# Moving where the Pool engine gates the final-layer bias inside the attention and output-projection schedule

A Trainium2 kernel in raw Bass, reviewed for correctness before it was run.

## The reference

~~~python
import numpy as np
import jax
import jax.numpy as jnp
def _softmax(x, axis=-1):
    return jax.nn.softmax(x, axis=axis)
def _gelu(x):
    return jax.nn.gelu(x, approximate=True)
def _silu(x):
    return jax.nn.silu(x)
def _sigmoid(x):
    return jax.nn.sigmoid(x)
def _layernorm(x, axis=-1, eps=1e-05):
    m = jnp.mean(x, axis=axis, keepdims=True)
    v = jnp.var(x, axis=axis, keepdims=True)
    return (x - m) / jnp.sqrt(v + eps)
def _scatter_add(tgt, idx, src, axis=0):
    return tgt.at[idx].add(src)
def _segment_sum(src, seg, n):
    return jax.ops.segment_sum(src, seg, n)
kernel_name = 'mk_flamingo_gated_d2_seqx_r8_498774'
def setup_inputs(seed: int=0):
    np.random.seed(seed)
    _w = jnp.asarray
    def _rec_inputs():
        import jax
        import jax.numpy as jnp
        _rk = jax.random.key(seed)
        x = 0.0001212 + 1 * jax.random.normal(jax.random.fold_in(_rk, 1), (8, 128, 512), jnp.float32)
        _lenS = 128 - jax.random.randint(jax.random.fold_in(_rk, 7), (8,), 0, max(1, 128 // 4) + 1, jnp.int32)
        _lenS2 = 128 - jax.random.randint(jax.random.fold_in(_rk, 8), (8,), 0, max(1, 128 // 4) + 1, jnp.int32)
        _ctx_4096P = jax.random.normal(jax.random.fold_in(_rk, 11), (8, 16, 512), jnp.float32)
        _ctx_4096c = jax.random.dirichlet(jax.random.fold_in(_rk, 511), 0.3 * jnp.ones((16,), jnp.float32), (8, 128))
        _ctx_4096t = jnp.einsum('bsk,bkd->bsd', _ctx_4096c, _ctx_4096P)
        _ctx_4096t = _ctx_4096t * jax.lax.rsqrt(jnp.mean(jnp.square(_ctx_4096t)) + 1e-12) * 0.953939
        ctx_4096 = -0.000125008 + 0.999885 * (_ctx_4096t + 0.3 * jax.random.normal(jax.random.fold_in(_rk, 611), (8, 128, 512), jnp.float32))
        _validS = jnp.arange(128)[None, :] < _lenS[:, None]
        _validS2 = jnp.arange(128)[None, :] < _lenS2[:, None]
        _causal = jnp.tril(jnp.ones((128, 128), dtype=bool))
        mask_BxSxS2_ff1 = jnp.where(jnp.ones((8, 128, 128), dtype=bool), 1.0, 0.0).astype(jnp.float32)
        _g = jax.random.normal(jax.random.fold_in(_rk, 9001), (2, 2), jnp.float32)
        _g = jnp.sign(_g) * jnp.maximum(jnp.abs(_g), 1.0) + (_g == 0) * 1.0
        g_xattn = _g[0]
        g_ffn = _g[1]
        return (x, ctx_4096, mask_BxSxS2_ff1, g_xattn, g_ffn)
    x, ctx_4096, mask_BxSxS2_ff1, g_xattn, g_ffn = _rec_inputs()
    def _L0_xattn_setup():
        import jax, jax.numpy as jnp
        import numpy as np
        N, C, S = (16, 64, 512)
        rng = jax.random.key(seed)
        k1, k2, k3 = jax.random.split(rng, 3)
        return {'key': jax.random.normal(k1, (N, C, S), dtype=jnp.float32), 'value': jax.random.normal(k2, (N, C, S), dtype=jnp.float32), 'query': jax.random.normal(k3, (N, C, S), dtype=jnp.float32)}
    _L0_xattn_all = _L0_xattn_setup()
    _L0_xattn_in = {k: v for k, v in _L0_xattn_all.items() if k in ()}
    del _L0_xattn_all
    def _L0_ffn_setup():
        import jax, jax.numpy as jnp
        import numpy as np
        BLOCK = 32
        EMAX = 2
        def _quant_elem(x, mbits):
            emin = 0.0
            max_norm = (2.0 - 2.0 ** (-mbits)) * 2.0 ** EMAX
            ax = jnp.abs(x)
            e = jnp.floor(jnp.log2(jnp.maximum(ax, 2.0 ** (-30))))
            e = jnp.maximum(e, emin)
            step = jnp.exp2(e - mbits)
            q = jnp.round(x / step) * step
            return jnp.clip(q, -max_norm, max_norm)
        def _mx_quant(x, mbits):
            s = x.shape
            xb = x.reshape(s[:-1] + (s[-1] // BLOCK, BLOCK))
            amax = jnp.max(jnp.abs(xb), axis=-1, keepdims=True)
            shared_exp = jnp.floor(jnp.log2(jnp.where(amax > 0, amax, 1.0))) - EMAX
            scale = jnp.exp2(shared_exp)
            q = _quant_elem(xb / scale, mbits) * scale
            return q.reshape(s)
        def _mx_linear(x, w):
            xq = _mx_quant(x, 3)
            wq = _mx_quant(w, 1)
            return jnp.matmul(xq, wq.T)
        key = jax.random.key(seed)
        k1, k2, k3, k4 = jax.random.split(key, 4)
        B, L, H, I = (2, 256, 512, 1376)
        return {'x': jax.random.normal(k1, (B, L, H), dtype=jnp.float32), 'w_gate': jax.random.normal(k2, (I, H), dtype=jnp.float32) * 0.02, 'w_up': jax.random.normal(k3, (I, H), dtype=jnp.float32) * 0.02, 'w_down': jax.random.normal(k4, (H, I), dtype=jnp.float32) * 0.02}
    _L0_ffn_all = _L0_ffn_setup()
    _L0_ffn_in = {k: v for k, v in _L0_ffn_all.items() if k in ('w_gate', 'w_up', 'w_down')}
    del _L0_ffn_all
    def _L1_xattn_setup():
        import jax, jax.numpy as jnp
        import numpy as np
        N_Q_HEADS = 32
        N_KV_HEADS = 8
        D_MODEL = 512
        D_K = 128
        D_V = 128
        ROPE_BASE = 10000.0
        def _rope(x):
            d = x.shape[-1]
            s = x.shape[2]
            inv_freq = 1.0 / ROPE_BASE ** (jnp.arange(0, d, 2, dtype=jnp.float32) / d)
            ang = jnp.arange(s, dtype=jnp.float32)[:, None] * inv_freq[None, :]
            cos = jnp.concatenate([jnp.cos(ang), jnp.cos(ang)], axis=-1)[None, None]
            sin = jnp.concatenate([jnp.sin(ang), jnp.sin(ang)], axis=-1)[None, None]
            x1, x2 = (x[..., :d // 2], x[..., d // 2:])
            rot = jnp.concatenate([-x2, x1], axis=-1)
            return x * cos + rot * sin
        key = jax.random.key(seed)
        ks = jax.random.split(key, 8)
        bs, s = (2, 128)
        inp = {'query': jax.random.normal(ks[0], (bs, s, D_MODEL), dtype=jnp.float32), 'key': jax.random.normal(ks[1], (bs, s, D_MODEL), dtype=jnp.float32), 'value': jax.random.normal(ks[2], (bs, s, D_MODEL), dtype=jnp.float32), 'mask': jnp.ones((bs, s, s), dtype=jnp.float32), 'wq': jax.random.normal(ks[3], (D_MODEL, N_Q_HEADS * D_K), dtype=jnp.float32) * 0.02, 'wk': jax.random.normal(ks[4], (D_MODEL, N_KV_HEADS * D_K), dtype=jnp.float32) * 0.02, 'wv': jax.random.normal(ks[5], (D_MODEL, N_KV_HEADS * D_V), dtype=jnp.float32) * 0.02, 'wo': jax.random.normal(ks[6], (N_Q_HEADS * D_V, D_MODEL), dtype=jnp.float32) * 0.02}
        return inp
    _L1_xattn_all = _L1_xattn_setup()
    _L1_xattn_in = {k: v for k, v in _L1_xattn_all.items() if k in ('wq', 'wk', 'wv', 'wo')}
    del _L1_xattn_all
    def _L1_ffn_setup():
        import jax, jax.numpy as jnp
        import numpy as np
        def sparsemax(z):
            E = z.shape[-1]
            z_sorted = -jnp.sort(-z, axis=-1)
            z_cum = jnp.cumsum(z_sorted, axis=-1)
            k = jnp.arange(1, E + 1, dtype=z.dtype)
            support = 1.0 + k * z_sorted > z_cum
            k_z = jnp.sum(support, axis=-1, keepdims=True)
            tau_sum = jnp.take_along_axis(z_cum, k_z.astype(jnp.int32) - 1, axis=-1)
            tau = (tau_sum - 1.0) / k_z.astype(z.dtype)
            return jnp.maximum(z - tau, 0.0)
        key = jax.random.key(seed)
        ks = jax.random.split(key, 6)
        B, S, D_IN, D_OUT, E, R = (8, 256, 512, 512, 8, 16)
        x = jax.random.normal(ks[0], (B, S, D_IN), dtype=jnp.float32)
        W_base = jax.random.normal(ks[1], (D_OUT, D_IN), dtype=jnp.float32) * D_IN ** (-0.5)
        b_base = jax.random.normal(ks[2], (D_OUT,), dtype=jnp.float32) * 0.01
        W_router = jax.random.normal(ks[3], (E, D_IN), dtype=jnp.float32) * D_IN ** (-0.5)
        b_router = jnp.zeros((E,), dtype=jnp.float32)
        lora_A = jax.random.normal(ks[4], (E, D_IN, R), dtype=jnp.float32) * D_IN ** (-0.5)
        lora_B = jnp.zeros((E, R, D_OUT), dtype=jnp.float32)
        return {'x': x, 'W_base': W_base, 'b_base': b_base, 'W_router': W_router, 'b_router': b_router, 'lora_A': lora_A, 'lora_B': lora_B}
    _L1_ffn_all = _L1_ffn_setup()
    _L1_ffn_in = {k: v for k, v in _L1_ffn_all.items() if k in ('W_base', 'b_base', 'W_router', 'b_router', 'lora_A', 'lora_B')}
    del _L1_ffn_all
    return {'x': x, 'ctx_4096': ctx_4096, 'mask_BxSxS2_ff1': mask_BxSxS2_ff1, 'g_xattn': g_xattn, 'g_ffn': g_ffn, 'L0_ffn_w_gate': _L0_ffn_in['w_gate'], 'L0_ffn_w_up': _L0_ffn_in['w_up'], 'L0_ffn_w_down': _L0_ffn_in['w_down'], 'L1_xattn_wq': _L1_xattn_in['wq'], 'L1_xattn_wk': _L1_xattn_in['wk'], 'L1_xattn_wv': _L1_xattn_in['wv'], 'L1_xattn_wo': _L1_xattn_in['wo'], 'L1_ffn_W_base': _L1_ffn_in['W_base'], 'L1_ffn_b_base': _L1_ffn_in['b_base'], 'L1_ffn_W_router': _L1_ffn_in['W_router'], 'L1_ffn_b_router': _L1_ffn_in['b_router'], 'L1_ffn_lora_A': _L1_ffn_in['lora_A'], 'L1_ffn_lora_B': _L1_ffn_in['lora_B']}
def reference(x, ctx_4096, mask_BxSxS2_ff1, g_xattn, g_ffn, L0_ffn_w_gate, L0_ffn_w_up, L0_ffn_w_down, L1_xattn_wq, L1_xattn_wk, L1_xattn_wv, L1_xattn_wo, L1_ffn_W_base, L1_ffn_b_base, L1_ffn_W_router, L1_ffn_b_router, L1_ffn_lora_A, L1_ffn_lora_B):
    import jax
    import jax.numpy as jnp
    def _L0_xattn_ref(key, value, query):
        import jax, jax.numpy as jnp
        import numpy as np
        N, C, S = (16, 64, 512)
        KC = key.shape[1]
        sim = jnp.einsum('ncs,nds->ncd', key, query) * KC ** (-0.5)
        sim = jax.nn.softmax(sim, axis=1)
        context = jnp.einsum('ncd,nds->ncs', sim, value)
        return context
    def _L0_ffn_ref(x, w_gate, w_up, w_down):
        import jax, jax.numpy as jnp
        import numpy as np
        BLOCK = 32
        EMAX = 2
        def _quant_elem(x, mbits):
            emin = 0.0
            max_norm = (2.0 - 2.0 ** (-mbits)) * 2.0 ** EMAX
            ax = jnp.abs(x)
            e = jnp.floor(jnp.log2(jnp.maximum(ax, 2.0 ** (-30))))
            e = jnp.maximum(e, emin)
            step = jnp.exp2(e - mbits)
            q = jnp.round(x / step) * step
            return jnp.clip(q, -max_norm, max_norm)
        def _mx_quant(x, mbits):
            s = x.shape
            xb = x.reshape(s[:-1] + (s[-1] // BLOCK, BLOCK))
            amax = jnp.max(jnp.abs(xb), axis=-1, keepdims=True)
            shared_exp = jnp.floor(jnp.log2(jnp.where(amax > 0, amax, 1.0))) - EMAX
            scale = jnp.exp2(shared_exp)
            q = _quant_elem(xb / scale, mbits) * scale
            return q.reshape(s)
        def _mx_linear(x, w):
            xq = _mx_quant(x, 3)
            wq = _mx_quant(w, 1)
            return jnp.matmul(xq, wq.T)
        gate = _mx_linear(x, w_gate)
        up = _mx_linear(x, w_up)
        inter = jax.nn.silu(gate) * up
        return _mx_linear(inter, w_down)
    def _L1_xattn_ref(query, key, value, mask, wq, wk, wv, wo):
        import jax, jax.numpy as jnp
        import numpy as np
        N_Q_HEADS = 32
        N_KV_HEADS = 8
        D_MODEL = 512
        D_K = 128
        D_V = 128
        ROPE_BASE = 10000.0
        def _rope(x):
            d = x.shape[-1]
            s = x.shape[2]
            inv_freq = 1.0 / ROPE_BASE ** (jnp.arange(0, d, 2, dtype=jnp.float32) / d)
            ang = jnp.arange(s, dtype=jnp.float32)[:, None] * inv_freq[None, :]
            cos = jnp.concatenate([jnp.cos(ang), jnp.cos(ang)], axis=-1)[None, None]
            sin = jnp.concatenate([jnp.sin(ang), jnp.sin(ang)], axis=-1)[None, None]
            x1, x2 = (x[..., :d // 2], x[..., d // 2:])
            rot = jnp.concatenate([-x2, x1], axis=-1)
            return x * cos + rot * sin
        bs, s, _ = query.shape
        g = N_Q_HEADS // N_KV_HEADS
        q = (query @ wq).reshape(bs, s, N_Q_HEADS, D_K).transpose(0, 2, 1, 3)
        k = (key @ wk).reshape(bs, s, N_KV_HEADS, D_K).transpose(0, 2, 1, 3)
        v = (value @ wv).reshape(bs, s, N_KV_HEADS, D_V).transpose(0, 2, 1, 3)
        q = _rope(q)
        k = _rope(k)
        scale = jnp.sqrt(jnp.float32(D_K))
        qg = q.reshape(bs, N_KV_HEADS, g, s, D_K)
        scores = jnp.einsum('bhgqd,bhkd->bhgqk', qg, k) / scale
        masked = jnp.where(mask[:, None, None].astype(bool), scores, -1000000000.0)
        w = jax.nn.softmax(masked, axis=-1)
        out = jnp.einsum('bhgqk,bhkd->bhgqd', w, v)
        out = out.reshape(bs, N_Q_HEADS, s, D_V).transpose(0, 2, 1, 3).reshape(bs, s, N_Q_HEADS * D_V)
        return out @ wo
    def _L1_ffn_ref(x, W_base, b_base, W_router, b_router, lora_A, lora_B):
        import jax, jax.numpy as jnp
        import numpy as np
        def sparsemax(z):
            E = z.shape[-1]
            z_sorted = -jnp.sort(-z, axis=-1)
            z_cum = jnp.cumsum(z_sorted, axis=-1)
            k = jnp.arange(1, E + 1, dtype=z.dtype)
            support = 1.0 + k * z_sorted > z_cum
            k_z = jnp.sum(support, axis=-1, keepdims=True)
            tau_sum = jnp.take_along_axis(z_cum, k_z.astype(jnp.int32) - 1, axis=-1)
            tau = (tau_sum - 1.0) / k_z.astype(z.dtype)
            return jnp.maximum(z - tau, 0.0)
        base_out = jnp.einsum('bsd,od->bso', x, W_base) + b_base
        logits = jnp.einsum('bsd,ed->bse', x, W_router) + b_router
        weights = sparsemax(logits)
        h = jnp.einsum('bsd,edr->bser', x, lora_A)
        expert_out = jnp.einsum('bser,bse,ero->bso', h, weights, lora_B)
        return base_out + expert_out
    x = x + jnp.tanh(g_xattn[0]) * _L0_xattn_ref(ctx_4096, ctx_4096, _layernorm(x, axis=-1))
    x = x + jnp.tanh(g_ffn[0]) * _L0_ffn_ref(_layernorm(x, axis=-1), L0_ffn_w_gate, L0_ffn_w_up, L0_ffn_w_down)
    x = x + jnp.tanh(g_xattn[1]) * _L1_xattn_ref(_layernorm(x, axis=-1), ctx_4096, ctx_4096, mask_BxSxS2_ff1, L1_xattn_wq, L1_xattn_wk, L1_xattn_wv, L1_xattn_wo)
    x = x + jnp.tanh(g_ffn[1]) * _L1_ffn_ref(_layernorm(x, axis=-1), L1_ffn_W_base, L1_ffn_b_base, L1_ffn_W_router, L1_ffn_b_router, L1_ffn_lora_A, L1_ffn_lora_B)
    return x
_drawn_inputs = setup_inputs
def setup_inputs(seed=0):
    import zlib
    import numpy as np
    out = dict(_drawn_inputs(seed))
    spreads = {'g_ffn': (-1.0, 0.2), 'L1_ffn_b_router': (0.0, 0.29), 'L1_ffn_lora_B': (0.0, 0.1)}
    factors = {'L1_xattn_wq': 3.918, 'L1_xattn_wk': 3.899, 'L1_ffn_b_base': 8.0}
    for name, (base, spread) in spreads.items():
        noise = np.random.default_rng([zlib.crc32(name.encode()), seed]).standard_normal(out[name].shape)
        drawn = base * np.exp(spread * noise) if base else spread * noise
        out[name] = jnp.asarray(drawn.astype(out[name].dtype))
    for name, factor in factors.items():
        out[name] = (out[name] * factor).astype(out[name].dtype)
    return out
~~~

## The kernel before

This version deadlocked:

~~~text
DeadlockException: Deadlock detected!
simulate(): machine quiescent with 33 timeline(s) still parked — deadlock:
  core 0 I-3633: parked on SemWait { wait: SyncWait { sync_type: semaphore, id: 197, ant_name: Some("s_wolo"), wait_mode: sem_ge_imm, wait_value: Some(1), wait_reg: None }, receive_overhead_ns: 0 }
  core 0 I-3879: parked on SemWait { wait: SyncWait { sync_type: semaphore, id: 215, ant_name: Some("s_dbias"), wait_mode: sem_ge_imm, wait_value: Some(32), wait_reg: None }, receive_overhead_ns: 35 }
  core 0 I-3881: parked on DeviceAcquire { device: Engine { engine: Pool, component: WAIT_STAGE }, role: OTHER, parts: DeviceParts { mask: 65535, mode: 0 } }
  core 0 I-4185: parked on SemWait { wait: SyncWait { sync_type: semaphore, id: 216, ant_name: Some("s_wbT"), wait_mode: sem_ge_imm, wait_value: Some(3), wait_reg: None }, receive_overhead_ns: 8 }
  core 0 I-4187: parked on DeviceAcquire { device: Engine { engine: Activation, component: WAIT_STAGE }, role: OTHER, parts: DeviceParts { mask: 65535, mode: 0 } }
  core 0 I-4189: parked on DeviceAcquire { device: Engine { engine: Activation, component: WAIT_STAGE }, role: OTHER, parts: DeviceParts { mask: 65535, mode: 0 } }
  core 0 I-4191: parked on DeviceAcquire { device: Engine { engine: Activation, component: WAIT_STAGE }, role: OTHER, parts: DeviceParts { mask: 65535, mode: 0 } }
[cut]
~~~

Parts that the change does not touch are left out, as marked.

~~~python
from contextlib import ExitStack
import concourse.bass as bass
from concourse import mybir
from concourse.alu_op_type import AluOpType as ALU
ACT = mybir.ActivationFunctionType
F32 = mybir.dt.float32
F32R = mybir.dt.float32r
BF16 = mybir.dt.bfloat16
FP8 = mybir.dt.float8e4
I32 = mybir.dt.int32
AX_X = mybir.AxisListType.X
P = 128
B = 8
S = 128
T = B * S
D = 512
C = D // P
HQ, G, DH = 32, 8, 128
R = HQ // G
HALF = T // 2
INTER = 1376
IC = -(-INTER // P)
ILAST = INTER - (IC - 1) * P
BLK = 32
E, RANK = 8, 16
EPS = 1e-5
EXP_BITS = 0x7F800000
TINY = 2.0 ** -100
L0_SCALE = float(S) ** -0.5
L1_SCALE = float(DH) ** -0.5
BIG = 1.5e38
def build(nc, x, ctx_in, mask, g_xattn, g_ffn, w_gate, w_up, w_down, wq, wk, wv, wo,
          W_base, b_base, W_router, b_router, lora_A, lora_B, table, out):
    kt_dram = nc.dram_tensor("kt_scratch", (G, DH, T), F32).ap()
    v_dram = nc.dram_tensor("v_scratch", (B, S, G * DH), F32).ap()
    xf = x
    root = ExitStack()
    with root:
        def sem(name):
            return root.enter_context(nc.semaphore(name))
        def alloc(stack, name, shape, dt):
            return stack.enter_context(nc.sbuf_tensor(name, shape, dt))
        def bank(stack, name, shape, dt):
            return stack.enter_context(nc.psum_tensor(name, shape, dt))
# ... lines 45 to 47 left out
        gates = alloc(root, "gates", [P, 4], F32)
        tg = alloc(root, "tg", [P, 4], F32)
        neg_half = alloc(root, "neg_half", [P, 1], F32)
        x_res = alloc(root, "x_res", [P, B, D], F32)
# ... lines 52 to 89 left out
        def over_seqs(tab_ap):
            return tab_ap.unsqueeze(1).broadcast_to([P, B // 2, S])
        def wq_split_hi(act, w, h):
            act.wait_ge(s_wqraw[h], 4 * (w - h) + 16)
# ... lines 94 to 167 left out
        with ExitStack() as mid:
            wguT = alloc(mid, "wguT", [P, 2, C, INTER], BF16)
            wdT = alloc(mid, "wdT", [P, IC, D], BF16)
            with ExitStack() as st:
# ... lines 172 to 183 left out
                WQ = INTER
# ... lines 185 to 188 left out
                NB = INTER // BLK
# ... lines 190 to 212 left out
                NT = IC + C
                UNITS = 16
                KV0 = 2
                STEPS = UNITS + KV0
# ... lines 217 to 223 left out
                def scale_view(s_ap, t):
                    return s_ap[0:tile_rows(t), 0:blocks_of(t)].unsqueeze(2).broadcast_to([tile_rows(t), blocks_of(t), BLK])
                @blk.sync
                def _(sp):
                    sp.dma_start(tab[:, :, :], table.rearrange("p (a n) -> p a n", a=3)).then_inc(s_tab, 16)
                    sp.dma_start(gates[:, 0:2], g_xattn.rearrange("(a n) -> a n", a=1).broadcast_to([P, 2])).then_inc(s_gates, 16)
                    sp.dma_start(gates[:, 2:4], g_ffn.rearrange("(a n) -> a n", a=1).broadcast_to([P, 2])).then_inc(s_gates, 16)
                    def load_w(t):
                        need(sp, s_wu, t - 2)
# ... lines 233 to 311 left out
                def _(act):
                    act.wait_ge(s_gates, 32)
                    act.activation(tg[:, :], gates[:, :], ACT.Tanh).then_inc(s_tg, 1)
                    act.wait_ge(s_tab, 16)
                    act.activation(ident16[:, :], ident, ACT.Copy).then_inc(s_tg, 1)
# ... lines 317 to 373 left out
                def _(dve):
# ... lines 375 to 437 left out
                    for t in range(STEPS):
# ... lines 439 to 454 left out
                        if 0 <= b3 < B:
                            dve.wait_ge(s_av, b3 + 1)
                            dve.wait_ge(s_tg, 1)
                            dve.scalar_tensor_tensor(x_res[:, b3, :], bo[:, :], tg[:, 0:1], x_res[:, b3, :],
                                                     ALU.mult, ALU.add).then_inc(s_res, 1)
                        if t < NT:
# ... lines 461 to 559 left out
            with ExitStack() as st:
                NBX = D // BLK
                NBI = INTER // BLK
# ... lines 563 to 580 left out
                NTL = [(0, 512), (512, 512), (1024, INTER - 1024)]
# ... lines 582 to 589 left out
                UNITS_AT = {B: (0, 1), B + 1: (2,), B + 2: (3,)}
# ... lines 591 to 598 left out
                def over_block(sc, j, n):
                    return sc[:, j, :].unsqueeze(2).broadcast_to([P, n // BLK, BLK])
                @blk.sync
                def _(sp):
# ... lines 603 to 647 left out
                def _(dve):
# ... lines 649 to 680 left out
                    for s in range(B + 3):
# ... lines 682 to 702 left out
                        if 2 <= s < B + 2:
                            b = s - 2
                            dve.wait_ge(s_dn, b + 1)
                            dve.scalar_tensor_tensor(x_res[:, b, :], bd[:, :], tg[:, 2:3], x_res[:, b, :],
                                                     ALU.mult, ALU.add).then_inc(s_res1, 1)
                            dve.wait_ge(s_res1, b + 1)
# ... lines 709 to 763 left out
                            x_from_psum(s + 1)
                        if B - R <= s < B:
                            wq_split_hi(act, s - B + R, s - B + R)
                        if s >= 3:
                            b = s - 3
                            act.wait_ge(s_n2T, b + 1)
                            act.activation(xT_hi[:, :, b * P:(b + 1) * P], by_chunk(bn2[:, :]), ACT.Copy).then_inc(s_n2hi, 1)
                        if s == B:
                            inner_from_psum(B - 1)
                @blk.tensor
                def _(pe):
                    def transpose_x(b):
                        pe.wait_ge(s_xq, b + 1)
                        for c in range(C):
                            last = pe.transpose(bxt[:, c * P:(c + 1) * P], x_q[:, c * P:(c + 1) * P], ident16[:, :])
                        last.then_inc(s_xqT, 1)
                    def transpose_inner(b):
                        pe.wait_ge(s_iq, b + 1)
                        need(pe, s_iqTc, b)
                        for i in range(IC):
                            n = ILAST if i == IC - 1 else P
                            last = pe.transpose(bit[i // 8][0:n, (i % 8) * P:(i % 8 + 1) * P],
                                                i_q[:, i * P:i * P + n], ident16[:, :])
                        last.then_inc(s_iqT, 1)
                    def down(b):
                        pe.wait_ge(s_iqTc, b + 1)
                        need(pe, s_res1, b)
                        for i in range(IC):
                            n = ILAST if i == IC - 1 else P
                            last = pe.matmul(bd[:, :], i_qT[0:n, b % 2, i, :], wdT[0:n, i, :], start=(i == 0), stop=(i == IC - 1))
                        last.then_inc(s_dn, 1)
                    def transpose_output(b):
                        pe.wait_ge(s_applied, output_norms(b))
                        need(pe, s_n2lo, b)
                        for c in range(C):
                            last = pe.transpose(bn2[:, c * P:(c + 1) * P], xn2[:, c * P:(c + 1) * P], ident)
                        last.then_inc(s_n2T, 1)
                    transpose_x(0)
                    for s in range(B + 3):
                        if s < B:
                            pe.wait_ge(s_xqTc, s + 1)
                            for i, (o, n) in enumerate(NTL):
                                q = 3 * s + i
                                need(pe, s_mul, q - 1)
                                for j in range(2):
                                    for c in range(C):
                                        last = pe.matmul(gu[q % 2][j][:, 0:n], x_qT[:, c, :], wguT[:, j, c, o:o + n],
                                                         start=(c == 0), stop=(c == C - 1))
                                last.then_inc(s_gu, 1)
                        for u in units_at(s):
                            pe.wait_ge(s_mul, 3 * B)
                            pe.wait_ge(s_n2lo, B // 2)
                            queries(pe, u, b_u[u], 0, u, u + 1)
                        if 1 <= s < B:
                            transpose_inner(s - 1)
                        if 2 <= s < B + 2:
                            down(s - 2)
                        if s >= 3:
                            transpose_output(s - 3)
                        if s == B:
                            transpose_inner(s - 1)
                        if s + 1 < B:
                            need(pe, s_iqTc, s)
                            transpose_x(s + 1)
        with ExitStack() as st:
            WIN = 16
            NWIN = G * B // WIN
            wo_raw = alloc(st, "wo_raw", [P, 2, D], F32)
            wo_hi = alloc(st, "wo_hi", [P, 2, R, D], F32R)
            wo_lo = alloc(st, "wo_lo", [P, 2, R, D], F32R)
            sc_m = alloc(st, "sc_m", [P, R, S], F32)
            pr = alloc(st, "pr", [P, R, S], F32)
            pn = alloc(st, "pn", [P, R, S], F32)
            nmax = alloc(st, "nmax", [P, 2, R], F32)
            rsum = alloc(st, "rsum", [P, R], F32)
            rinv = alloc(st, "rinv", [P, R], F32)
            pT = alloc(st, "pT", [P, R, S], F32)
            oT_hi = alloc(st, "oT_hi", [P, 2, R, S], F32R)
            oT_lo = alloc(st, "oT_lo", [P, 2, R, S], F32R)
            b_s = [bank(st, f"c_s{i}", [P, 512], F32) for i in range(2)]
            b_q = [bank(st, f"c_q{i}", [P, 512], F32) for i in range(2)]
            b_pt = bank(st, "c_pt", [P, 512], F32)
            b_ot = bank(st, "c_ot", [P, 512], F32)
            b_o = [bank(st, f"c_o{i}", [P, 512], F32) for i in range(2)]
            s_woraw = [sem("s_woraw0"), sem("s_woraw1")]
            s_wohi, s_wolo = sem("s_wohi"), sem("s_wolo")
            s_sc, s_msk, s_mx0, s_mx, s_ex, s_ri, s_nrm = (sem(n) for n in ("s_sc", "s_msk", "s_mx0", "s_mx", "s_ex", "s_ri", "s_nrm"))
            s_pT, s_pTc, s_oT, s_ohi, s_olo, s_o, s_acc = (sem(n) for n in ("s_pT", "s_pTc", "s_oT", "s_ohi", "s_olo", "s_o", "s_acc"))
            ER = E * RANK
            NRT = E + ER
            GRP = B // 2
            wb_hi = split1[:, 0, :].rearrange("p (c n) -> p c n", c=C)
            wb_lo = split1[:, 1, :].rearrange("p (c n) -> p c n", c=C)
            wr_raw = alloc(st, "wr_raw", [E, D], F32)
            ra = alloc(st, "ra", [P, C, NRT], F32)
            ra_hi = alloc(st, "ra_hi", [P, C, NRT], F32R)
            ra_lo = alloc(st, "ra_lo", [P, C, NRT], F32R)
            lb = alloc(st, "lb", [P, D], F32)
            bias_b = alloc(st, "bias_b", [P, D], F32)
            bias_r = alloc(st, "bias_r", [P, E], F32)
            kvec = alloc(st, "kvec", [P, GRP, E], F32)
            going = alloc(st, "going", [P, GRP, E], F32)
            z = alloc(st, "z", [P, 7, GRP, E], F32)
            per_tok = alloc(st, "per_tok", [P, 4, GRP], F32)
            hw = sc_m[:, :, :].rearrange("p b (e r) -> p b e r", e=E)
            hwT = pr[:, :, :]
            b_lg = [b_s[0], b_s[1], b_pt, b_ot]
            b_hw = [b_s[0], b_pt]
            b_x, b_y = b_q[0], b_q[1]
            s_dr, s_da, s_db, s_dbias = (sem(n) for n in ("s_dr", "s_da", "s_db", "s_dbias"))
            s_wbT, s_wbhi, s_wblo, s_rT, s_rTc, s_rahi, s_ralo = (
                sem(n) for n in ("s_wbT", "s_wbhi", "s_wblo", "s_rT", "s_rTc", "s_rahi", "s_ralo"))
            s_n3T, s_n3hi, s_n3lo, s_xb = (sem(n) for n in ("s_n3T", "s_n3hi", "s_n3lo", "s_xb"))
            s_lg, s_hw, s_hT, s_hTc, s_base, s_y, s_lora, s_yo = (
                sem(n) for n in ("s_lg", "s_hw", "s_hT", "s_hTc", "s_base", "s_y", "s_lora", "s_yo"))
            s_out, s_kvec, s_gbias = sem("s_out"), sem("s_kvec"), sem("s_gbias")
            NORMS = 3 * B
            blk = st.enter_context(nc.Block())
            LAST = WIN - 1
            def with_scores(j, last):
                return not (last and j > LAST)
            def with_output(j, last):
                return j >= 1 and not (last and j - 1 > LAST)
            def with_projection(j, last):
                return j >= 2 and not (last and j - 2 > LAST)
            def with_unit(j, last):
                return not (last and j + 4 > LAST)
            def splits(k, j, last):
                b = j % 8
                more = not (last and j >= 8)
                return (8 * k + 4 * (j // 8 + 1), b - 1 if more and 1 <= b <= 4 else None,
                        b - 4 if more and b >= 4 else None, (j // 8 + 1) % 2)
            def run_steps(eng, step, after_first=None):
                step(0, 0, False)
                if after_first:
                    after_first()
                step(0, 1, False)
                with eng.Fori(0, NWIN - 1) as k:
                    for j in range(2, WIN + 2):
                        step(k, j, False)
                for j in range(2, END):
                    step(NWIN - 1, j, True)
            J_NORM, J_TRANS, J_BASE = 10, 11, 12
            J_GROUP0, J_GROUP1 = WIN + 1, WIN + 3
            END = J_BASE + B
            def batch_at(j, last, first):
                return j - first if last and 0 <= j - first < B else None
            @blk.sync
            def _(sp):
                def load_wo(slot, g, h):
                    sp.dma_start(wo_raw[:, slot, :], wo[bass.ds((g * R + h) * DH, DH), :]).then_inc(s_woraw[slot], 16)
                def query_weights(g, w0):
                    for h in range(R):
                        sp.wait_ge(s_wqlo, w0 - R + h + 1)
                        load_wq(sp, g, h)
                def output_weights(g, w0, h0):
                    for h in (h0, h0 + 1):
                        need(sp, s_wolo, w0 + h - 1)
                        load_wo(h % 2, g, h)
                sp.dma_start(wr_raw[:, :], W_router).then_inc(s_dr, 16)
                output_weights(0, 0, 0)
                output_weights(0, 0, 2)
                query_weights(1, R)
                output_weights(1, R, 0)
                for e in range(E):
                    sp.dma_start(ra[:, :, E + e * RANK:E + (e + 1) * RANK],
                                 lora_A[e].rearrange("(c p) r -> p c r", p=P)).then_inc(s_da, 16)
                sp.dma_start(lb[:, :], lora_B.rearrange("e r o -> (e r) o")).then_inc(s_db, 16)
                sp.dma_start(bias_b[:, :], b_base.rearrange("(a n) -> a n", a=1).broadcast_to([P, D])).then_inc(s_dbias, 16)
                sp.dma_start(bias_r[:, :], b_router.rearrange("(a n) -> a n", a=1).broadcast_to([P, E])).then_inc(s_dbias, 16)
                def window(k, last):
                    for j in range(1 if last else 2):
                        g, w = 2 * k + 1 + j, 8 * k + R * (1 + j)
                        sp.wait_ge(s_o, 16 * k + 8 * j + 1)
                        load_kv_heads(sp, (1 + j) % 2, g)
                        if not last:
                            query_weights(g + 1, w + R)
                        output_weights(g, w, 2)
                        if not last:
                            output_weights(g + 1, w + R, 0)
                with sp.Fori(0, NWIN - 1) as k:
                    window(k, False)
                window(NWIN - 1, True)
                for b in range(B):
                    sp.wait_ge(s_yo, b + 1)
                    sp.dma_start(out[b], x_res[:, b, :]).then_inc(s_out, 16)
                sp.wait_ge(s_out, 16 * B)
            @blk.gpsimd
            def _(pool):
                def normalise(n):
                    pool.wait_ge(s_ri, n + 1)
                    need(pool, s_pT, n)
                    pool.tensor_tensor(pn[:, :, :], pr[:, :, :], rinv[:, :].unsqueeze(2).broadcast_to([P, R, S]),
                                       ALU.mult).then_inc(s_nrm, 1)
                def step(k, j, last):
                    n = WIN * k + j
                    if with_scores(j, last):
                        normalise(n)
                    if with_unit(j, last):
                        sin_part(pool, n + 4)
                    b = batch_at(j, last, J_TRANS)
                    if b is not None:
                        pool.wait_ge(s_applied, NORMS + b + 1)
                        pool.tensor_tensor(x_res[:, b, :], x_res[:, b, :], bias_b[:, :], ALU.add).then_inc(s_xb, 1)
                    if batch_at(j, last, J_NORM) is not None:
                        ln_root(pool)
                for e in range(E):
                    pool.memset(kvec[:, :, e], float(e + 1))
                pool.memset(going[:, :, 0], 0.0)
                pool.memset(going[:, :, 1:E], 1.0).then_inc(s_kvec, 1)
                pool.wait_ge(s_dbias, 32)
                pool.tensor_tensor(bias_b[:, :], bias_b[:, :], tg[:, 3:4].broadcast_to([P, D]), ALU.mult).then_inc(s_gbias, 1)
                pool.wait_ge(s_gbias, 1)
                run_steps(pool, step)
            @blk.scalar
            def _(act):
                def wo_split(w, h, par):
                    act.wait_ge(s_woraw[h % 2], 8 * w + 16 - 8 * (h % 2))
                    act.activation(wo_hi[:, par, h, :], wo_raw[:, h % 2, :], ACT.Copy).then_inc(s_wohi, 1)
                def exps(n):
                    act.wait_ge(s_mx, n + 1)
                    need(act, s_nrm, n)
                    for h in range(R):
                        last = act.activation(pr[:, h, :], sc_m[:, h, :], ACT.Exp, bias=nmax[:, 1, h:h + 1], scale=L1_SCALE,
                                              accum_out=rsum[:, h:h + 1])
                    last.then_inc(s_ex, 1)
                def back(m):
                    act.wait_ge(s_pT, m + 1)
                    act.activation(pT[:, :, :], by_chunk(b_pt[:, :]), ACT.Copy).then_inc(s_pTc, 1)
                def out_hi(m, par):
                    act.wait_ge(s_oT, m + 1)
                    act.activation(oT_hi[:, par, :, :], by_chunk(b_ot[:, :]), ACT.Copy).then_inc(s_ohi, 1)
                def step(k, j, last):
                    n = WIN * k + j
                    b = batch_at(j, last, J_TRANS)
                    if b is not None:
                        need(act, s_n3T, b)
                        ln_apply(act, x_res[:, b, :], xn[:, :])
                    w, wq_head, wo_head, par = splits(k, j, last)
                    if wq_head is not None:
                        act.wait_ge(s_qmm, 8 * (2 * k + j // 8) + 4 + wq_head + 1)
                        wq_split_hi(act, w + wq_head, wq_head)
                    if wo_head is not None:
                        wo_split(w + wo_head, wo_head, par)
                    if with_output(j, last):
                        back(n - 1)
                    if with_scores(j, last):
                        exps(n)
                    if with_unit(j, last):
                        swap(act, n + 4, b_q[j % 2])
                    if last and j == J_BASE:
                        act.wait_ge(s_rTc, 1)
                        act.wait_ge(s_da, 16 * E)
                        act.activation(ra_hi[:, :, :], ra[:, :, :], ACT.Copy).then_inc(s_rahi, 1)
                    if b is not None:
                        act.wait_ge(s_n3T, b + 1)
                        act.activation(xT_hi[:, :, b * P:(b + 1) * P], by_chunk(b_x[:, :]), ACT.Copy).then_inc(s_n3hi, 1)
                    if with_output(j, last):
                        out_hi(n - 1, (j - 1) % 2)
                def split_weights():
                    act.wait_ge(s_rT, 1)
                    act.activation(ra[:, :, 0:E], b_ot[:, 0:C * E].rearrange("p (c e) -> p c e", c=C), ACT.Copy).then_inc(s_rTc, 1)
                    for c in range(C):
                        act.wait_ge(s_wbT, c + 1)
                        act.activation(wb_hi[:, c, :], b_o[c % 2][:, :], ACT.Copy).then_inc(s_wbhi, 1)
                    for h in range(R):
                        wo_split(h, h, 0)
                run_steps(act, step, split_weights)
                for g in range(2):
                    act.wait_ge(s_hT, g + 1)
                    need(act, s_lora, GRP * g)
                    act.activation(hwT[:, :, :], by_chunk(b_hw[g][:, :]), ACT.Copy).then_inc(s_hTc, 1)
            @blk.vector
            def _(dve):
                def wo_split(w, h, par):
                    dve.wait_ge(s_wohi, w + 1)
                    dve.tensor_tensor(wo_lo[:, par, h, :], wo_raw[:, h % 2, :], wo_hi[:, par, h, :].bitcast(F32),
                                      ALU.subtract).then_inc(s_wolo, 1)
                def mask_and_max(n, par, b):
                    dve.wait_ge(s_sc, n + 1)
                    need(dve, s_ex, n)
                    dve.tensor_tensor(sc_m[:, :, :], by_chunk(b_s[par][:, :]),
                                      mask_lim[:, b, :].unsqueeze(1).broadcast_to([P, R, S]), ALU.min).then_inc(s_msk, 1)
                    dve.wait_ge(s_msk, n + 1)
                    dve.tensor_reduce(nmax[:, 0, :], sc_m[:, :, :], AX_X, ALU.max).then_inc(s_mx0, 1)
                    dve.wait_ge(s_mx0, n + 1)
                    dve.tensor_scalar(nmax[:, 1, :], nmax[:, 0, :], -L1_SCALE, None, ALU.mult).then_inc(s_mx, 1)
                def recip(n):
                    dve.wait_ge(s_ex, n + 1)
                    need(dve, s_nrm, n)
                    dve.reciprocal(rinv[:, :], rsum[:, :]).then_inc(s_ri, 1)
                def out_lo(m, par):
                    dve.wait_ge(s_ohi, m + 1)
                    dve.tensor_tensor(oT_lo[:, par, :, :], by_chunk(b_ot[:, :]), oT_hi[:, par, :, :].bitcast(F32),
                                      ALU.subtract).then_inc(s_olo, 1)
                def residual(m, par, b):
                    dve.wait_ge(s_o, m + 1)
                    dve.scalar_tensor_tensor(x_res[:, b, :], b_o[par][:, :], tg[:, 1:2], x_res[:, b, :],
                                             ALU.mult, ALU.add).then_inc(s_acc, 1)
                def step(k, j, last):
                    n = WIN * k + j
                    w, wq_head, wo_head, par = splits(k, j, last)
                    if wq_head is not None:
                        wq_split_lo(dve, w + wq_head, wq_head)
                    if wo_head is not None:
                        wo_split(w + wo_head, wo_head, par)
                    if with_scores(j, last):
                        mask_and_max(n, j % 2, j % 8)
                        recip(n)
                    if with_unit(j, last):
                        cos_part(dve, n + 4, b_q[j % 2])
                    b = batch_at(j, last, J_TRANS)
                    if b is not None and j < WIN + 1:
                        input_lo(b)
                    if last and j == J_BASE:
                        dve.wait_ge(s_rahi, 1)
                        dve.tensor_tensor(ra_lo[:, :, :], ra[:, :, :], ra_hi[:, :, :].bitcast(F32),
                                          ALU.subtract).then_inc(s_ralo, 1)
                    if with_output(j, last):
                        out_lo(n - 1, (j - 1) % 2)
                    if with_unit(j, last):
                        rotate(dve, n + 4, (j + 4) % 8 // 4, (j + 4) % 4)
                    if with_projection(j, last):
                        residual(n - 2, j % 2, (j - 2) % 8)
                    if batch_at(j, last, J_NORM) is not None:
                        dve.wait_ge(s_acc, n - 2 + 3)
                        ln_stats(dve, x_res[:, j - J_NORM, :])
                    if b is not None and j >= WIN + 1:
                        input_lo(b)
                    if last and j == J_GROUP0:
                        sparsemax(0)
                    if last and j == J_GROUP1:
                        sparsemax(1)
                    if batch_at(j, last, J_BASE) is not None:
                        base(j - J_BASE)
                def input_lo(b):
                    dve.wait_ge(s_n3hi, b + 1)
                    toks = slice(b * P, (b + 1) * P)
                    dve.tensor_tensor(xT_lo[:, :, toks], by_chunk(b_x[:, :]), xT_hi[:, :, toks].bitcast(F32),
                                      ALU.subtract).then_inc(s_n3lo, 1)
                def base(b):
                    dve.wait_ge(s_base, b + 1)
                    dve.wait_ge(s_xb, b + 1)
                    dve.scalar_tensor_tensor(x_res[:, b, :], b_y[:, :], tg[:, 3:4], x_res[:, b, :], ALU.mult, ALU.add).then_inc(s_y, 1)
                def lora(b):
                    dve.wait_ge(s_lora, b + 1)
                    dve.wait_ge(s_y, b + 1)
                    dve.scalar_tensor_tensor(x_res[:, b, :], b_o[b % 2][:, :], tg[:, 3:4], x_res[:, b, :],
                                             ALU.mult, ALU.add).then_inc(s_yo, 1)
                def sparsemax(g):
                    zl, zs, zc, kz, sup, on, w = (z[:, i] for i in range(7))
                    count, total, inv, tau = (per_tok[:, i, :] for i in range(4))
                    def flat(ap):
                        return ap.rearrange("p b e -> p (b e)")
                    def over_experts(ap):
                        return ap.unsqueeze(2).broadcast_to([P, GRP, E])
                    dve.wait_ge(s_lg, g + 1)
                    for i in range(2):
                        lg = b_lg[2 * g + i][:, 0:2 * NRT].rearrange("p (b n) -> p b n", b=2)
                        a = mark(dve.tensor_tensor(zl[:, 2 * i:2 * i + 2, :], lg[:, :, 0:E],
                                                   bias_r[:, :].unsqueeze(1).broadcast_to([P, 2, E]), ALU.add))
                    dve.wait_ge(s_dve, a)
                    for b in range(GRP):
                        a = mark(dve.max(zs[:, b, :], zl[:, b, :]))
                    dve.wait_ge(s_dve, a)
                    mark(dve.tensor_tensor_scan(flat(zc), flat(going[:, :, :]), flat(zs), 0.0, ALU.mult, ALU.add))
                    link(dve, dve.tensor_tensor(kz, zs, kvec[:, :, :], ALU.mult))
                    link(dve, dve.scalar_tensor_tensor(flat(sup), flat(kz), 1.0, flat(zc), ALU.add, ALU.is_gt))
                    link(dve, dve.tensor_reduce(count, sup, AX_X, ALU.add))
                    mark(dve.reciprocal(inv, count))
                    link(dve, dve.tensor_tensor(on, kvec[:, :, :], over_experts(count), ALU.is_equal))
                    link(dve, dve.tensor_tensor(on, on, zc, ALU.mult))
                    link(dve, dve.tensor_reduce(total, on, AX_X, ALU.add))
                    link(dve, dve.scalar_tensor_tensor(tau, total, 1.0, inv, ALU.subtract, ALU.mult))
                    link(dve, dve.tensor_tensor(w, zl, over_experts(tau), ALU.subtract))
                    link(dve, dve.tensor_scalar(w, w, 0.0, None, ALU.max))
                    need(dve, s_hT, g)
                    for i in range(2):
                        lg = b_lg[2 * g + i][:, 0:2 * NRT].rearrange("p (b n) -> p b n", b=2)
                        for b in range(2):
                            dve.tensor_tensor(hw[:, 2 * i + b, :, :], lg[:, b, E:NRT].rearrange("p (e r) -> p e r", e=E),
                                              w[:, 2 * i + b, :].unsqueeze(2).broadcast_to([P, E, RANK]),
                                              ALU.mult).then_inc(s_hw, 1)
                def split_weights():
                    for c in range(C):
                        dve.wait_ge(s_wbhi, c + 1)
                        dve.tensor_tensor(wb_lo[:, c, :], b_o[c % 2][:, :], wb_hi[:, c, :].bitcast(F32),
                                          ALU.subtract).then_inc(s_wblo, 1)
                    dve.drain().then_inc(s_acc, 2)
                    for h in range(R):
                        wo_split(h, h, 0)
                    dve.wait_ge(s_kvec, 1)
                run_steps(dve, step, split_weights)
                for b in range(B):
                    lora(b)
            @blk.tensor
            def _(pe):
                def scores(n, par, b, g2, q_ready, kv_ready):
                    pe.wait_ge(s_qrot, q_ready)
                    pe.wait_ge(s_kv[g2], kv_ready)
                    for h in range(R):
                        last = pe.matmul(b_s[par][:, h * S:(h + 1) * S], qT[:, b // 4, h, (b % 4) * S:(b % 4 + 1) * S],
                                         kt_sb[:, g2, b * S:(b + 1) * S], start=True, stop=True)
                    last.then_inc(s_sc, 1)
                def transposes(m):
                    pe.wait_ge(s_nrm, m + 1)
                    for h in range(R):
                        last = pe.transpose(b_pt[:, h * S:(h + 1) * S], pn[:, h, :], ident)
                    last.then_inc(s_pT, 1)
                def weigh_v(m, g2, b):
                    pe.wait_ge(s_pTc, m + 1)
                    need(pe, s_olo, m)
                    pe.matmul(b_ot[:, :], v_sb[:, g2, b, :], pT[:, :, :], start=True, stop=True).then_inc(s_oT, 1)
# ... lines 1177 to 1184 left out
                def step(k, j, last):
# ... lines 1186 to 1191 left out
                    bt, bb = batch_at(j, last, J_TRANS), batch_at(j, last, J_BASE)
                    if bt is not None and j <= WIN:
                        transpose_input(bt)
                    if bb is not None and j <= WIN:
                        base(bb)
                    if with_unit(j, last):
# ... lines 1198 to 1201 left out
                    if with_projection(j, last):
                        project(n - 2, j % 2, (j - 2) // 8 % 2, 8 * k + 4 * ((j - 2) // 8) + 4)
                    if bt is not None and j > WIN:
                        transpose_input(bt)
                    if last and j == J_GROUP0:
                        logits(0)
                    if last and j == J_GROUP1:
                        logits(1)
                    if bb is not None and j > WIN:
                        base(bb)
                    if last and j == J_GROUP0 + 1:
                        transpose_weighted(0)
                def transpose_input(b):
# ... lines 1215 to 1271 left out
_INS = ['x', 'ctx_4096', 'mask_BxSxS2_ff1', 'g_xattn', 'g_ffn', 'L0_ffn_w_gate', 'L0_ffn_w_up', 'L0_ffn_w_down',
# ... lines 1273 to 1280 left out
def kernel(**inputs):
# ... lines 1282 to 1291 left out
    for key, a in arrays.items():
        args.append(nc.dram_tensor(key, a.shape, _mybir.dt.from_np(a.dtype), kind="ExternalInput").ap())
    args.append(nc.dram_tensor("out_0_dram", (B, S, D), F32, kind="ExternalOutput").ap())
# ... lines 1295 to 1298 left out
~~~

## The change

The last layer adds `tanh(g_ffn[1]) * b_base` to the residual on the Pool engine, so the broadcast bias is scaled once by `tg[:, 3:4]` before use. The change does that scaling in the last window at step `J_NORM`, one step before the first batch needs it, instead of before Pool's first attention step. Pool can then normalise probabilities and compute rotary sine parts from the start, while the sync engine reaches the bias loads behind its weight loads.

~~~diff
--- before.py
+++ after.py
@@ -960,8 +960,13 @@
                     if with_scores(j, last):
                         normalise(n)
                     if with_unit(j, last):
                         sin_part(pool, n + 4)
+                    if last and j == J_NORM:
+                        pool.wait_ge(s_dbias, 32)
+                        pool.tensor_tensor(bias_b[:, :], bias_b[:, :], tg[:, 3:4].broadcast_to([P, D]),
+                                           ALU.mult).then_inc(s_gbias, 1)
+                        pool.wait_ge(s_gbias, 1)
                     b = batch_at(j, last, J_TRANS)
                     if b is not None:
                         pool.wait_ge(s_applied, NORMS + b + 1)
                         pool.tensor_tensor(x_res[:, b, :], x_res[:, b, :], bias_b[:, :], ALU.add).then_inc(s_xb, 1)
@@ -970,11 +975,8 @@
                 for e in range(E):
                     pool.memset(kvec[:, :, e], float(e + 1))
                 pool.memset(going[:, :, 0], 0.0)
                 pool.memset(going[:, :, 1:E], 1.0).then_inc(s_kvec, 1)
-                pool.wait_ge(s_dbias, 32)
-                pool.tensor_tensor(bias_b[:, :], bias_b[:, :], tg[:, 3:4].broadcast_to([P, D]), ALU.mult).then_inc(s_gbias, 1)
-                pool.wait_ge(s_gbias, 1)
                 run_steps(pool, step)
             @blk.scalar
             def _(act):
                 def wo_split(w, h, par):
~~~

## The check

The check is the build for the chip, then a run in the instruction-level simulator with its race detector on. The run must end, and the outputs must be finite and agree with the reference within bounds. The ways it can end:

A. it passes
B. a data race: two accesses to the same memory (SBUF, PSUM or DRAM) that nothing orders, a PSUM bank conflict among them
C. a semaphore race: a wait that different increments can meet, or an increment or clear that is not ordered with a wait and can change what the wait sees
D. deadlock or hang: instructions wait on each other for ever, whether the build finds the cycle, the simulator stops, or the run times out
E. NaN or inf turns up in an output or on the way
F. wrong values: finite, but they differ from the reference by more than the check allows
G. a read of memory that was never written or still holds another tile's data, or an access out of bounds
H. the build refuses the kernel: no space, an operand or instruction that the hardware rules do not allow, or a check of the builder such as low-precision accumulation
I. the chip stops the program with an error

## The review, before the run

**Why the earlier version stopped.** Pool waited `s_dbias >= 32` ahead of `run_steps`. SP issues the bias loads only after `output_weights(0, 0, 2)`, whose first wait is `s_wolo >= 1`. DVE raises `s_wolo` in `split_weights`, after `step(0, 0)`. That step contains `rotate(dve, 4, ...)`, which by its name and place needs Pool's `sin_part(pool, 4)`. The trace fits this cycle: SP on `s_wolo`, Pool on `s_dbias`, ACT on `s_wbT >= 3`. ACT's wait fits PE lacking a `b_o` bank that DVE has not read.

**Is the cycle gone?** Pool now runs four kinds of memset and enters `step(0, 0)`.
- `normalise(0)` needs `s_ri >= 1`, which DVE and ACT supply within step 0. `sin_part` follows and DVE leaves `rotate`.
- DVE `split_weights` frees both `b_o` banks, so ACT gets chunks 2 and 3.
- `wo_split` waits on `s_woraw` are 16, 16, 32, 32. The first two loads are unconditional. The next two need `s_wolo` 1 and 2, which heads 0 and 1 give.
- `output_weights(1, R, 0)` needs `s_wolo` 3 and 4, which heads 2 and 3 give. SP then issues `lora_A`, `lora_B` and both biases before its window loop.

**Later SP trips.** In window 0, `query_weights(2, 8)` needs `s_wqlo` 5 to 8, reached at steps 1 to 4. `output_weights(1, 4, 2)` needs `s_wolo` 5 and 6, reached at steps 4 and 5. Its loads are used at steps 6 and 7. The order is feasible and repeats by group.

**Placement and trip count.** `last and j == J_NORM` is true once, at k=3, j=10. `last` is False throughout the `Fori`, so scaling is not repeated. The first bias use is at `J_TRANS` = 11. `s_gbias` gets one increment and one wait of 1.

**`bias_b`.** Two DMAs add 16 each to `s_dbias`, and the wait for the full 32 covers both. Scaling is in place on Pool, then `pool.wait_ge(s_gbias, 1)` orders later Pool reads. No other engine reads it.

**`bias_r`.** This is the doubtful side effect: `sparsemax` reads it with no `s_dbias` wait of its own, and Pool's early wait is gone. Pool's new wait at j=10 precedes its `s_xb` increment at j=11. DVE `base(0)` waits `s_xb >= 1` at j=12. `sparsemax(0)` runs at j=17, so the DMA is ordered through Pool.

**`tg`.** ACT writes it in the first block and DVE waited `s_tg`. Pool has waited on DVE's `s_ri` well before j=10.

**`x_res`.** At j=10, `residual` finishes batch 0, and `s_acc` is 2 + 59 = 61 = n - 2 + 3. DVE takes statistics, Pool the root, and ACT applies at j=11. Pool adds after `s_applied >= NORMS + b + 1`. DVE `base` waits `s_xb`, `lora` waits `s_y`, and the store waits `s_yo`. Other batches use disjoint slices.

**New stall at j=10.** The block sits before `ln_root(pool)`. Its only outside dependency is `s_dbias`, whose DMAs SP issued long before, so it adds no cycle.

**Bank reuse in the tail.** `b_x` is `b_q[0]`, last used by a unit at j=10. ACT's apply at j=11 follows its swap and the DVE statistics. `b_y` is last used at j=11, and `input_lo(0)` follows `cos_part`. Logits at j=17 and j=19 take score, transpose and output banks after their last consumers.

**Values.** The sum is x + tg·b + tg·y + tg·lora, as in the reference, in fp32. The operand form already built before the move.

**Least trusted.** The steps after step 0 were never reached in the failing run. PE's `step`, `base` and LoRA bodies are partly hidden, so another wait or hazard may be waiting there. The visible parts close.

A 0.74, B 0.07, C 0.02, D 0.08, E 0.01, F 0.05, G 0.01, H 0.01, I 0.01

Forecast: A

## The result

The version passed the check.

## Why

**The cycle in the earlier version, in code order.**
- SP's stream: `output_weights(0, 0, 2)` waits for `s_wolo` to reach 0 + 2 - 1 = 1. Both bias DMAs stand further down.
- Pool's stream: `pool.wait_ge(s_dbias, 32)` stood above `run_steps(pool, step)`, so above every `normalise` and `sin_part` of its steps.
- DVE's stream: `step(0, 0)` comes first, with `rotate(dve, 4, ...)` in it. `split_weights`, whose `wo_split` raises `s_wolo`, comes after.

So Pool waited for SP's bias loads, SP waited for DVE's `s_wolo`, and DVE, still in step 0, needed something from Pool. The trace shows the first two waits, `s_dbias` at 32 and `s_wolo` at 1. ACT's wait for `s_wbT` at 3 is chunk `c=2` of its `split_weights`, so ACT had left step 0.

**Why the move breaks it.** Pool now enters step 0 after its memsets. DVE can reach `split_weights` and raise `s_wolo` to 4. Those counts release SP's loads for heads 2 and 3 (waits 1 and 2) and `output_weights(1, R, 0)` (waits 3 and 4). SP then issues the bias loads before its `Fori`. The two versions differ only in where Pool's three bias statements stand; one deadlocked and one passed.

**The new wait cannot close a second cycle.** It runs at k=3, j=10. The key, value and weight loads of the later groups stand after the bias loads in SP's stream, so SP issued the biases long before Pool gets there.

**Scaled once, and in time.** `if last and j == J_NORM:` holds once, since every `Fori` step passes `False`. The first add of `bias_b` is at `J_TRANS` = 11, one step later. Without `last`, the in-place multiply would repeat in each window and shrink the bias. Placed after the `J_TRANS` block and tested at j=11, it would let batch 0 take the ungated bias. Neither slip was run.

**`bias_b`.** The two DMAs give 16 each, so 32 is reached only when both have landed. A wait for 16 could be met by parts of both transfers, as the Trainium skill explains in "DMA: Bandwidth & Descriptors". `pool.wait_ge(s_gbias, 1)` orders the later adds after the multiply.

**`bias_r`.** `sparsemax` has no wait on `s_dbias`. Its order comes through Pool: the wait at j=10, `.then_inc(s_xb, 1)` at j=11, then `dve.wait_ge(s_xb, b + 1)` in `base(0)` at j=12. `sparsemax(0)` runs at j = WIN + 1 = 17. Had the scaling left Pool without another `s_dbias` wait on this path, no wait on `s_dbias` would stand ahead of that read. This was not run.

**`x_res`.** Pool adds after `s_applied`, `base` waits for `s_xb`, `lora` for `s_y`, and the store for `s_yo`. The change leaves this chain alone.

**Not settled.** The printed part of the trace has no line that can be tied to DVE. The bodies of `rotate` and `sin_part` are left out, so that DVE was still in step 0, and stood at `rotate`, is an inference. Much of PE's tail is also left out; there the pass itself is the evidence.

## On a chip

The order rests on semaphore waits in the code, and the bias wait uses the full DMA count, which the Trainium skill ("DMA: Bandwidth & Descriptors") gives as the point where all data has landed. "ScalarE: Activation LUTs" in the Trainium skill reports measured `exp` errors up to 165 ULP for inputs in [1,2). No chip run is shown, so run time and agreement there are not run.

## The review in hindsight

The forecast was right. The deciding step was to follow SP's stream with counts: `s_woraw` waits of 16, 16, 32, 32, then `s_wolo` 1 to 4, ending in "SP then issues `lora_A`, `lora_B` and both biases before its window loop." That shows the new Pool wait has its producer ahead of it. The second good step was `bias_r`: the review saw that a buffer outside the moved lines had depended on the old early wait, and found the path through `s_xb`.

One count is wrong. The review has "`s_acc` is 2 + 59 = 61 = n - 2 + 3". At k=3, j=10, n is 16 * 3 + 10 = 58. `residual` has then run for m = 0 to 56, which is 57 increments; with the 2 from `dve.drain().then_inc(s_acc, 2)` that makes 59, and the wait is 58 - 2 + 3 = 59. Both sides of the equation were off by two, so the conclusion survived. `NWIN` = 4 and the definition of `n` give the right number.

"Four kinds of memset" is also loose: Pool has three memset statements before its first step.

## What to carry to other kernels

When a wait moves later in one engine's stream, place its producer in the issuing engine's stream and list the waits above that producer; the move helps only if none of them needs work that still stands behind the moved wait. Then look for every buffer the old wait covered, including those read by other engines with no wait of their own, and find the new chain that orders them. For an in-place update placed in a shared step function, count how often its condition holds and confirm that the first reader comes after it and is held by a wait on its completion.
